# A change to a kernel

A Trainium2 kernel in raw Bass. Each change is traced through the code before it is run; then its result is given, and at the end why.

## The inputs

From the reference program:

~~~python
kernel_name = 'mk_xattn_ffn_d4_seqx_r8_77b4ba'
~~~

The reference program's inputs, by name, type and shape:

~~~text
x: float32 [16, 64, 512]
ctx_4096: float32 [16, 64, 512]
mask_1x1xSxS2_ff0: float32 [1, 1, 64, 64]
L0_xattn_Wq: float32 [64, 64]
L0_xattn_bq: float32 [64]
L0_xattn_Wk: float32 [64, 64]
L0_xattn_bk: float32 [64]
L0_xattn_Wv: float32 [64, 64]
L0_xattn_bv: float32 [64]
L0_xattn_Wo: float32 [64, 64]
L0_xattn_bo: float32 [64]
L0_ffn_A: float32 [8, 16, 512]
L0_ffn_B: float32 [8, 512, 16]
L0_ffn_Wr: float32 [8, 512]
L0_ffn_br: float32 [8]
L1_xattn_Wq: float32 [1536, 512]
L1_xattn_Wk: float32 [384, 512]
L1_xattn_Wv: float32 [384, 512]
L1_xattn_Wo: float32 [512, 1536]
L1_ffn_A: float32 [4, 16, 512]
L1_ffn_B: float32 [4, 512, 16]
L1_ffn_Wr: float32 [4, 512]
L2_xattn_q_proj_w: float32 [4096, 512]
L2_xattn_k_proj_w: float32 [1024, 512]
L2_xattn_v_proj_w: float32 [1024, 512]
L2_xattn_o_proj_w: float32 [512, 4096]
L2_xattn_q_norm_w: float32 [128]
L2_xattn_k_norm_w: float32 [128]
L2_ffn_W_base: float32 [512, 512]
L2_ffn_b_base: float32 [512]
L2_ffn_W_router: float32 [8, 512]
L2_ffn_b_router: float32 [8]
L2_ffn_lora_A: float32 [8, 512, 16]
L2_ffn_lora_B: float32 [8, 16, 512]
L3_xattn_Wq: float32 [512, 4096]
L3_xattn_Wk: float32 [512, 1024]
L3_xattn_Wv: float32 [512, 1024]
L3_xattn_Wo: float32 [4096, 512]
L3_xattn_q_norm_w: float32 [128]
L3_xattn_k_norm_w: float32 [128]
L3_ffn_weight_packed: int32 [4096, 32]
L3_ffn_weight_scales: float32 [4096]
L3_ffn_weight_zeros: float32 [4096]
L3_ffn_bias: float32 [512]
~~~

## The kernel

This version passes the check below. Parts that the changes do not touch are left out, as marked.

~~~python
from contextlib import ExitStack
import numpy as np
import concourse.bass as bass
from concourse import mybir
ALU = mybir.AluOpType
ACT = mybir.ActivationFunctionType
AX = mybir.AxisListType
F32 = mybir.dt.float32
F32R = mybir.dt.float32r
I32 = mybir.dt.int32
P = 128
D = 512
KD = D // P
B, S = 16, 64
T = B * S // P
HG = 4
NB = 2
# ... lines 18 to 26 left out
class Attention:
    def __init__(self, groups, d, tiles, norm_eps, masked, slot0, n0, c0):
        self.groups, self.d, self.tiles, self.norm_eps, self.masked = groups, d, tiles, norm_eps, masked
        self.slot0, self.n0, self.c0 = slot0, n0, c0
        self.keys = S * tiles
        self.scale = float(d) ** -0.5
        self.steps = groups * T
        self.end = n0 + self.steps
        self.cols = HG * d + 2 * d
        self.packed = HG * d == 3 * P
        self.o_chunks = 3 if self.packed else HG
# ... lines 38 to 44 left out
def build(nc, a):
    L1 = Attention(4, 96, 2, None, False, 1, START, 4)
    L2 = Attention(8, 128, 1, 1e-5, True, 0, L1.end, L1.c0 + CHUNKS * 4 + 4)
    L3 = Attention(8, 128, 2, 1e-6, False, 1, L2.end, L2.c0 + CHUNKS * 8 + 4)
# ... lines 49 to 55 left out
    with ExitStack() as ctx:
# ... lines 57 to 63 left out
        HTh, o_e = at("hT_hi", [P, KD, B, S, 2], F32R, o)
        HTl, o = at("hT_lo", [P, KD, B, S, 2], F32R, o_e)
        w_at = o
        WQh = [None, None]; WQl = [None, None]; WOh = [None, None]; WOl = [None, None]
        for s in range(2):
# ... lines 69 to 73 left out
            WOh[s], o = at(f"wo_hi{s}", [P, HG, D], F32R, o)
            WOl[s], o = at(f"wo_lo{s}", [P, HG, D], F32R, o)
# ... lines 76 to 81 left out
        mask, o = at("mask", [P, S], F32, o)
# ... lines 83 to 102 left out
        qkh = [None, None]; vh = [None] * 4; vl = [None] * 4
# ... lines 104 to 109 left out
        qT, o = at("qT", [P, HG * P], F32, o)
        kT, o = at("kT", [P, 2 * P], F32, o)
        for s in range(4):
            vh[s], o = at(f"v_hi{s}", [P, 2 * P], F32R, o)
            vl[s], o = at(f"v_lo{s}", [P, 2 * P], F32R, o)
# ... lines 115 to 118 left out
        pTh, o = at("pT_hi", [P, 4 * P], F32R, o)
        pTl, o = at("pT_lo", [P, 4 * P], F32R, o)
        oTh, o = at("oT_hi", [P, 4 * P], F32R, o)
        oTl, o = at("oT_lo", [P, 4 * P], F32R, o)
# ... lines 123 to 155 left out
        spread_of = [None, None]
        for s in range(2):
            spread_of[s], o = at(f"head_spread_of{s}", [P, P], F32R, o)
            rspread[s], o = at(f"rec_spread{s}", [P, D], F32, o)
        pair_of = [None] * 4
        for s in range(2):
            pair_of[s], o = at(f"prods{s}", [P, 2, D], F32, o)
        assert o <= nc.sbuf_usable_end
        ETs, o = at("head_spread_in", [P, T, P], F32, HT_at)
        for s in range(2, 4):
            pair_of[s], o = at(f"prods{s}", [P, 2, D], F32, o)
        assert o <= w_at
        qk_prod = [pair_of[t // 2][:, t % 2, :] for t in range(T)]
        o = work
        psumd = [None] * 4
        for s in range(4):
            psumd[s], o = at(f"prod_pair{s}", [P, D], F32, o)
        rec, o = at("rec_l0", [P, D], F32, o)
        rech, o = at("rec_hi", [P, D], F32R, o)
        recl, o = at("rec_lo", [P, D], F32R, o)
        ctxT, o = at("ctxT", [P, KD, B * S], F32, wo0_at)
        assert o == wo0_at + 4 * KD * B * S and o >= w_at + 4 * (W0 + 1) * D
        pv_prod = qk_prod[0:4] + [None] * 4
        for s in range(4, 8):
            pv_prod[s], o = at(f"pv_prod{s}", [P, D], F32, o)
        o0, o = at("o_l0", [P, D], F32, o)
        assert o <= w_at + 4 * (W0 + 1) * D + 4 * T * KW
        eh = HTh.ap().rearrange("p k b j s -> p (k b j s)").rearrange("p (w t) -> p w t", w=W0)
        el = HTl.ap().rearrange("p k b j s -> p (k b j s)").rearrange("p (w t) -> p w t", w=W0)
        ps = {}
        for name in ("q", "kv", "qT", "kT", "s", "pT", "oT", "y"):
            ps[name] = ctx.enter_context(nc.psum_tensor("ps_" + name, [P, 512], F32))
        sems = {}
        def sem(name):
            if name not in sems:
                sems[name] = ctx.enter_context(nc.semaphore(name))
            return sems[name]
        STEP = {
            "pe": ["kv_mm", "q_mm", "qkT_mm", "s_mm", "pT_mm", "av_mm", "y_mm"],
            "act": ["v_hi", "qT_ev", "exp", "pT_hi", "oT_hi", "squared"],
            "dve": ["v_lo", "hat", "hat_k", "kT_ev", "smax", "ssub", "ssum", "srec", "prob", "pT_lo", "oT_lo", "x_add", "sumsq", "meansq"],
            "pool": ["rnorm"],
        }
        block = ctx.enter_context(nc.Block())
        def prime(eng, who):
            for name in STEP[who]:
                eng.sem_inc(sem(name), START)
        def tile_of(H, k, t, s):
# ... lines 204 to 209 stand in the diff
            return ps["qT"] if t == 0 else ps[("y", "oT", "kT")[(t - 1) % 3]]
        def norm_bank(phase, t):
            if phase % 2:
                return ps[("q", "kv")[t % 2]]
            return ps[("s", "pT", "qT", "kT", "s", "pT", "s", "pT")[t]]
        @block.sync
        def _(sp):
            sp.dma_start(w0[:, :, :], a["w0"]).then_inc(sem("w0_in"), 16)
            sp.dma_start(b0[:, :], a["b0"]).then_inc(sem("b0_in"), 16)
            for h in range(T // 2):
                sp.dma_start(ctxn[:, 2 * h:2 * h + 2, :], a["ctx"][2 * h * P:2 * (h + 1) * P, :].rearrange("(t p) d -> p t d", p=P))\
                    .then_inc(sem(f"ctx_in{h}"), 16)
            sp.dma_start(E0[:, :, :], a["head_sum"]).then_inc(sem("e_in"), 16)
            sp.dma_start(ETs[:, :, :], a["head_spread"]).then_inc(sem("e_in"), 16)
            sp.dma_start(ident[:, :], a["ident"]).then_inc(sem("small_in"), 16)
            sp.dma_start(mask[0:S, :], a["mask"]).then_inc(sem("small_in"), 16)
            sp.dma_start(mask[S:P, :], a["mask"]).then_inc(sem("small_in"), 16)
            sp.dma_start(knorm[:, :], a["knorm"]).then_inc(sem("small_in"), 16)
            sp.dma_start(rb[0][:, :], a["f0_rb"].partition_broadcast(P)).then_inc(sem("small_in"), 16)
            sp.dma_start(rb[1][:, :], a["f2_rb"].partition_broadcast(P)).then_inc(sem("small_in"), 16)
            sp.dma_start(tri[:, :], a["tri"].partition_broadcast(P)).then_inc(sem("small_in"), 16)
            sp.dma_start(bias[:, :], a["f2_bias"].partition_broadcast(P)).then_inc(sem("small_in"), 16)
            sp.dma_start(wsc[:, :, :], a["scales"].rearrange("(t p) g -> p t g", p=P)).then_inc(sem("small_in"), 16)
            sp.dma_start(wze[:, :, :], a["zeros"].rearrange("(t p) g -> p t g", p=P)).then_inc(sem("small_in"), 16)
            def load(c, k, src):
                if k >= 2:
                    sp.wait_ge(sem("w_lo"), k - 1)
                rows, n = src.shape[0], src.shape[1]
                sp.dma_start(stage[c % 2][0:rows, 0:n], src).then_inc(sem(f"stage{c % 2}"), 16)
            def load_experts(f, src):
                for c in range(KD):
                    load(c, f.c0 + c, src[c])
            def load_group(l, g, name):
                for c in range(KD):
                    load(c, l.c0 + g * CHUNKS + c, a[name + "_qkv"][bass.ds(g, 1), c].rearrange("o p n -> (o p) n"))
                for c in range(2):
                    load(c, l.c0 + g * CHUNKS + KD + c,
                         a[name + "_o"][bass.ds(g, 1), :, c * STG:c * STG + l.o_cols(c)].rearrange("o p n -> (o p) n"))
            for c in range(2):
                load(c, F0.c0 + c, a["f0_ar"][c])
            sp.wait_ge(sem("e_lo"), W0 // 2)
            sp.wait_ge(sem("e_lo_odd"), W0 // 2)
            sp.dma_start(ctxT[:, :, :], a["ctxT"].rearrange("k p t -> p k t")).then_inc(sem("ctxT_in"), 16)
            for c in range(2, KD):
                load(c, F0.c0 + c, a["f0_ar"][c])
            sp.wait_ge(sem("x_l0"), T + 1)
            sp.dma_start(Bf[:, :], a["f0_b"]).then_inc(sem("ff_in"), 16)
            for g in range(0, L1.groups):
                load_group(L1, g, "l1")
            load_experts(F1, a["f1_ar"])
            sp.wait_ge(sem("x_add"), L1.end)
# ... lines 261 to 264 left out
            sp.wait_ge(sem("x_add"), L2.end)
# ... lines 266 to 270 left out
            sp.wait_ge(sem("y_mm"), L3.end - T)
# ... lines 272 to 277 left out
        def _(pe):
# ... lines 279 to 283 left out
            def passes(out, groups):
                n = len(groups)
                for k, (sh, sl, mh, ml) in enumerate(groups):
                    pe.matmul(out, sh, mh, start=(k == 0), stop=False)
                    pe.matmul(out, sh, ml, start=False, stop=False)
                    last = pe.matmul(out, sl, mh, start=False, stop=(k == n - 1))
                return last
            def norm_T(phase, t):
# ... lines 292 to 296 left out
                for k in range(KD):
                    last = pe.transpose(bank[:, k * P:(k + 1) * P], xn[t % 2][:, k * P:(k + 1) * P], ident[:, :])
                last.then_inc(sem("ln_T"), 1)
            def windowed_attention():
                banks = ("q", "kv", "s", "qT", "kT", "pT")
# ... lines 302 to 317 left out
                def head_sums(w, h, m):
# ... lines 319 to 321 left out
                    for e in range(2):
                        last = pe.matmul(ps[("y", "oT")[h]][:, :], E0[:, 2 * m + e, :], qk_prod[2 * m + e],
                                         start=(m + e == 0), stop=(m + e == T // 2))
                    last.then_inc(sem("sum_mm"), 1)
# ... lines 326 to 331 left out
                banks = ("q", "kv", "qT", "kT")
# ... lines 333 to 338 left out
                def windowsum(t, h, k):
# ... lines 340 to 345 left out
                    pe.matmul(ps[("s", "pT")[h]][:, :], ident[:, :], psumd[k % 3][:, :], start=(k == 0),
                              stop=(k == SUMS - 1), skip_group_check=True).then_inc(sem("windowsum_mm"), 1)
                def weight_sum():
                    for w in range(W0):
                        pe.wait_ge(sem(("e_lo", "e_lo_odd")[w % 2]), w // 2 + 1)
                        for part, last in ((eh, False), (el, w == W0 - 1)):
                            ins = pe.matmul(ps["oT"][:, :], ident_r[:, :], part[:, w, :],
                                            start=(w == 0 and part is eh), stop=last)
# ... lines 354 to 360 left out
                def out(t):
                    pe.wait_ge(sem("o_l0"), t + 3)
                    pe.wait_ge(sem("x_l0"), t + 1)
                    pe.matmul(ps["oT"][:, :], w0[:, 3, :], o0[:, :], start=True, stop=True).then_inc(sem("y_l0"), 1)
# ... lines 365 to 388 left out
                pe.matmul(ps["pT"][:, :], ident[:, :], psumd[2][:, :], start=False, stop=False, skip_group_check=True)
                pe.wait_ge(sem("last_pair"), 1)
                pe.matmul(ps["pT"][:, :], ident[:, :], psumd[3][:, :], start=False, stop=True, skip_group_check=True)\
# ... lines 392 to 396 left out
            def dequantised_T(k):
                pe.wait_ge(sem("wdq"), 2)
                bank = ps[("qT", "kT", "s", "pT")[k]]
                wk = wdq[:, :, :, :, :].rearrange("p t g j e -> p t (g j e)")
                for o_ in range(4):
                    last = pe.transpose(bank[:, o_ * P:(o_ + 1) * P], wk[:, o_, k * P:(k + 1) * P], ident[:, :])
                last.then_inc(sem("wdq_T"), 1)
            def experts(f, phase, index, x_done, part=None):
# ... lines 405 to 412 left out
                def low_rank(t):
                    if cols:
# ... lines 415 to 417 left out
                        passes(lr_bank(t, cols), products(t, slice(off, off + cols)))\
                            .then_inc(sem("lr_mm"), 1)
                def dense(t):
                    if off:
# ... lines 422 to 428 left out
                        passes(dense_bank(t)[:, :], products(t, slice(0, D))).then_inc(sem("dense_mm"), 1)
                def gates_T(h):
                    pe.wait_ge(sem("gated"), 2 * index + h + 1)
                    for j in range(4):
                        last = pe.transpose(ps[("qT", "kT")[h]][0:f.er, j * P:j * P + P],
                                            gated[:, 4 * h + j, 0:f.er], ident[:, :])
                    last.then_inc(sem("gT_mm"), 1)
                def expand(t):
# ... lines 437 to 439 left out
                    pe.matmul(ps[("oT", "y", "q", "kv")[t % 4]][:, :], gT[0:f.er, t, :], Bf[0:f.er, :],
# ... lines 441 to 480 left out
                    pe.wait_ge(sem("dense_add"), T)
                for t in range(4):
                    expand(t)
                gates_T(1)
                for t in range(4, T):
                    expand(t)
            def attention(l, phase, fill):
                d, cols = l.d, l.cols
                def project(n, t, slot, g):
                    if t == 0:
                        pe.wait_ge(sem("w_lo"), g * CHUNKS + (l.c0 + KD))
                    pe.wait_ge(sem("ln_lo"), (phase - 1) * T + t + 1)
                    pe.wait_ge(sem("v_lo"), n)
                    pe.wait_ge(sem("hat_k"), n)
                    for j in range(l.tiles):
                        if l.tiles == 2:
                            st_ = lambda H, k: H[:, k, 2 * t + j, :, :].rearrange("p j s -> p (j s)")
                        else:
                            st_ = lambda H, k: tile_of(H, k, t, 0)
                        last = passes(ps["kv"][:, j * 2 * d:(j + 1) * 2 * d],
                                      [(st_(HTh, k), st_(HTl, k), WQh[slot][:, k, HG * d:cols],
                                        WQl[slot][:, k, HG * d:cols]) for k in range(KD)])
                    last.then_inc(sem("kv_mm"), 1)
                    pe.wait_ge(sem("hat"), n)
                    passes(ps["q"][:, 0:HG * d],
                           [(tile_of(HTh, k, t, 1), tile_of(HTl, k, t, 1),
                             WQh[slot][:, k, 0:HG * d], WQl[slot][:, k, 0:HG * d])
                            for k in range(KD)]).then_inc(sem("q_mm"), 1)
                def transpose_qk(n):
                    pe.wait_ge(sem("hat"), n + 1)
                    pe.wait_ge(sem("qT_ev"), n)
                    pe.wait_ge(sem("kT_ev"), n)
                    hat = qkh_of(n)
                    for h in range(HG):
                        pe.transpose(ps["qT"][0:d, h * P:(h + 1) * P], hat[:, h * d:(h + 1) * d], ident[:, :])
                    for j in range(l.tiles):
                        last = pe.transpose(ps["kT"][0:d, j * P:(j + 1) * P],
                                            hat[:, (HG + j) * d:(HG + j + 1) * d], ident[:, :])
                    last.then_inc(sem("qkT_mm"), 1)
                def scores(n):
                    pe.wait_ge(sem("qT_ev"), n + 1)
                    pe.wait_ge(sem("kT_ev"), n + 1)
                    pe.wait_ge(sem("ssub"), n)
                    for hp in range(2):
                        for b in range(NB):
                            c = (hp * NB + b) * l.keys
                            last = pe.matmul(ps["s"][:, c:c + l.keys], qT[0:d, (b * 2 + hp) * P:(b * 2 + hp + 1) * P],
                                             kT[0:d, b * l.keys:(b + 1) * l.keys], start=True, stop=True)
                    last.then_inc(sem("s_mm"), 1)
# ... lines 530 to 535 stand in the diff
                                c = (hp * NB + b) * P
                                last = pe.transpose(ps["pT"][:, (b * 2 + hp) * P:(b * 2 + hp + 1) * P],
                                                    sc[:, c:c + P], ident[:, :])
                    else:
                        for hp in range(2):
                            last = pe.transpose(ps["pT"][:, hp * P:(hp + 1) * P], sc[:, hp * P:(hp + 1) * P],
                                                ident[:, :])
                    last.then_inc(sem("pT_mm"), 1)
                def values(n, v):
                    pe.wait_ge(sem("pT_lo"), n + 1)
                    pe.wait_ge(sem("v_lo"), n + 1)
                    pe.wait_ge(sem("oT_lo"), n)
                    if l.tiles == 2:
                        for b in range(NB):
                            c = slice(b * 2 * P, (b + 1) * 2 * P)
# ... lines 551 to 557 stand in the diff
                        pe.wait_ge(sem("w_lo"), g * CHUNKS + (l.c0 + CHUNKS))
                    pe.wait_ge(sem("oT_lo"), n + 1)
                    pe.wait_ge(sem("x_add"), n)
                    passes(ps["y"][:, :], [(oTh[:, h * P:(h + 1) * P], oTl[:, h * P:(h + 1) * P], WOh[slot][:, h, :], WOl[slot][:, h, :])
                                           for h in range(l.o_chunks)]).then_inc(sem("y_mm"), 1)
                slots = [(l.slot0 + h) % 2 for h in range(2)]
                n0 = l.n0
                qkh_of = lambda n: qkh[parity[0]]
                parity = [0]
                for t in range(4):
                    norm_T(phase, t)
                pe.wait_ge(sem("ctx_lo"), KD)
                project(n0, 0, slots[0], 0)
                for t in range(4, T):
                    norm_T(phase, t)
                transpose_qk(n0)
                project(n0 + 1, 1, slots[0], 0)
                pe.wait_ge(sem("ln_lo"), phase * T)
                scores(n0)
                last_i = l.groups // 2 - 1
                for i in range(0, l.groups // 2):
                    for s in range(2 * T):
                        n = i * (2 * T) + (n0 + s)
                        def full_step():
                            u = (s + 2) % (2 * T)
                            project(n + 2, u % T, slots[u // T], i * 2 + (s + 2) // T)
                            transpose_qk(n + 1)
                            transpose_p(n)
                            if s == 0:
                                if i > 0:
                                    project_out(n - 1, T - 1, slots[1], 0)
                            else:
                                project_out(n - 1, (s - 1) % T, slots[(s - 1) // T], i * 2 + (s - 1) // T)
                            scores(n + 1)
                            values(n, s % 4)
                        parity[0] = (s + 1) % 2
                        if s < 2 * T - 2:
                            full_step()
                            continue
                        if i < last_i:
                            full_step()
                        if i > last_i - 1:
                            if s == 2 * T - 2:
                                pe.wait_ge(sem("v_lo"), l.end)
                                pe.wait_ge(sem("hat"), l.end)
                                norm_T(phase + 1, 0)
                                norm_T(phase + 1, 1)
                                transpose_qk(n + 1)
                            project_out(n - 1, s - 1 - T, slots[1], i * 2 + 1)
# ... lines 607 to 616 left out
                project_out(l.end - 1, T - 1, slots[1], 0)
# ... lines 618 to 623 left out
            attention(L1, 2, ahead(F1, 3, 1, L1.end))
            experts(F1, 3, 1, L1.end)
            attention(L2, 4, ahead(F2, 5, 2, L2.end))
            experts(F2, 5, 2, L2.end)
            attention(L3, 6, ahead(None, 7, 3, L3.end))
            experts(None, 7, 3, L3.end)
        @block.scalar
        def _(act):
# ... lines 632 to 637 left out
            def copy(out, in_):
                return act.activation(out, in_, ACT.Copy)
            def cut_hi(c, k, out, rows, n, src_view=None):
# ... lines 641 to 644 left out
                copy(out, src).then_inc(sem("w_hi"), 1)
# ... lines 646 to 663 left out
            def norm_hi(phase, t):
                act.wait_ge(sem("ln_T"), (phase - 1) * T + t + 1)
                copy(HTh[:, :, 2 * t:2 * t + 2, :, 1], norm_bank(phase, t)[:, :].rearrange("p (k b j) -> p k b j", k=KD, b=NB))\
                    .then_inc(sem("ln_hi"), 1)
            def windowed_attention():
                act.wait_ge(sem("b0_in"), 16)
                for m in range(3 * T):
# ... lines 671 to 676 left out
                    act.activation(dst, ps[("q", "kv", "s", "qT", "kT", "pT")[m % 6]][:, :], ACT.Identity, bias=b0[:, j:j + 1])\
                        .then_inc(sem("l0_ev"), 1)
                act.wait_ge(sem("e_in"), 32)
                copy(ETr[:, :, :], ETs[:, :, :]).then_inc(sem("e_cast"), 1)
                def dots_out(w, h):
                    act.wait_ge(sem("sum_mm"), w * (T // 2) + (T // 2 + 4))
                    copy(row(dots, w + 1), ps[("y", "oT")[h]][:, :]).then_inc(sem("dots_ev"), 1)
# ... lines 684 to 687 left out
                copy(ident_r[:, :], ident[:, :]).then_inc(sem("e_cast"), 1)
                act.wait_ge(sem("e_cast"), 1)
                for i in range(0, W0 // 2):
                    for h in range(2):
                        w = i * 2 + h
                        act.wait_ge(sem("e_sub"), w + 1)
                        act.activation(row(dots, w + 1), row(dots, w + 1), ACT.Exp, scale=float(S // H0) ** -0.5)\
                            .then_inc(sem("e_exp"), 1)
                    for h in range(2):
                        w = i * 2 + h
                        act.wait_ge(sem("e_exp"), w + 1)
                        copy(row(eh, w), row(dots, w + 1)).then_inc(sem("e_hi"), 1)
                for i in range(0, T // 2):
                    for h in range(2):
                        t = i * 2 + h
                        act.wait_ge(sem("spread_mm"), t * W0 + W0)
                        copy(spread_of[h][:, :], row(ETr, t)).then_inc(sem("spread_of"), 1)
                        if h == 0:
# ... lines 706 to 708 left out
                            if i < 1:
                                copy(rech[:, :], rec[:, :]).then_inc(sem("rec_hi"), 1)
                        act.wait_ge(sem("rspread_mm"), t + 1)
                        act.wait_ge(sem("o_l0"), t + 1)
                        copy(rspread[h][:, :], ps["y"][:, :]).then_inc(sem("rspread_ev"), 1)
            def experts(f, phase, cuts):
                index = (phase - 1) // 2
                def low_rank(t):
                    act.wait_ge(sem("lr_mm"), index * T + max(t, 1) + 1)
                    copy(lr[:, t, 0:f.cols], lr_bank(t, f.cols)).then_inc(sem("lr_ev"), 1)
# ... lines 719 to 723 left out
                def gates_T(h):
                    act.wait_ge(sem("gT_mm"), 2 * index + h + 1)
                    copy(gT[0:f.er, 4 * h:4 * h + 4, :].rearrange("p t n -> p (t n)"),
                         ps[("qT", "kT")[h]][0:f.er, :]).then_inc(sem("gT_ev"), 1)
# ... lines 728 to 736 left out
                gate_exp(0)
                norm_hi(phase, 4)
                norm_hi(phase, 5)
                norm_x(phase, 6)
                norm_x(phase, 7)
                cut_some(1)
                for t in range(4, 6):
                    low_rank(t)
                    norm_hi(phase, t + 2)
                gates_T(0)
                cut_some(2)
                low_rank(6)
                low_rank(7)
                gate_exp(1)
                cut_some(3)
                gates_T(1)
                cut_some(4)
                norm_x(phase + 1, 0)
                norm_x(phase + 1, 1)
                for t in range(4):
                    norm_hi(phase + 1, t)
                    norm_x(phase + 1, t + 2)
            def dequantised_hi(k):
                act.wait_ge(sem("wdq_T"), k + 1)
                copy(WQh[1][:, k, 0:D], ps[("qT", "kT", "s", "pT")[k]][:, :]).then_inc(sem("wdq_hi"), 1)
            def attention(l, f, phase):
                d = l.d
                def v_and_squares(n, v):
                    act.wait_ge(sem("kv_mm"), n + 1)
                    act.wait_ge(sem("av_mm"), n - 3)
                    kv = ps["kv"][:, 0:l.tiles * 2 * d].rearrange("p (j c) -> p j c", j=l.tiles)
                    if l.norm_eps is not None:
                        act.wait_ge(sem("sumsq"), n - NORM0)
                        act.activation(sq[:, HG * d:(HG + l.tiles) * d].rearrange("p (j c) -> p j c", j=l.tiles),
                                       kv[:, :, 0:d], ACT.Square)
                    copy(vh[v][:, 0:l.tiles * d].rearrange("p (j c) -> p j c", j=l.tiles), kv[:, :, d:2 * d])\
                        .then_inc(sem("v_hi"), 1)
                    if l.norm_eps is not None:
                        act.wait_ge(sem("q_mm"), n + 1)
                        act.activation(sq[:, 0:HG * d], ps["q"][:, 0:HG * d], ACT.Square).then_inc(sem("squared"), 1)
                def qT_out(n):
                    act.wait_ge(sem("qkT_mm"), n + 1)
                    act.wait_ge(sem("s_mm"), n)
                    copy(qT[0:d, :].rearrange("p (b h q) -> p h b q", b=NB, h=HG),
                         ps["qT"][0:d, :].rearrange("p (h b q) -> p h b q", h=HG, b=NB)).then_inc(sem("qT_ev"), 1)
                def exps(n):
                    act.wait_ge(sem("ssub"), n + 1)
                    act.activation(sc[:, 0:4 * l.keys], sc[:, 0:4 * l.keys], ACT.Exp,
                                   scale=1.0 if l.masked else l.scale).then_inc(sem("exp"), 1)
# ... lines 786 to 805 stand in the diff
                    copy(by_head(oTh)[:, :, 0:3], from_batch(ps["oT"])[:, :, 0:3])
                    for c in range(3):
                        last = copy(oTh[d:P, c * P:(c + 1) * P].rearrange("p (b q) -> p b q", b=NB), tail_of(c))
                    last.then_inc(sem("oT_hi"), 1)
                def tail_of(c):
                    return ps["oT"][c * 32:(c + 1) * 32, :].rearrange("p (b h q) -> p h b q", b=NB, h=HG)[:, 3]
                slots = [(l.slot0 + h) % 2 for h in range(2)]
                n0 = l.n0
                v_and_squares(n0, 0)
                norm_hi(phase, 4)
                norm_x(phase, 6)
                norm_hi(phase, 5)
                norm_x(phase, 7)
                norm_hi(phase, 6)
                norm_hi(phase, 7)
                qT_out(n0)
                v_and_squares(n0 + 1, 1)
                last_i = l.groups // 2 - 1
                for i in range(0, l.groups // 2):
                    for s in range(2 * T):
                        n = i * (2 * T) + (n0 + s)
                        if s == 0:
                            if i > 0:
                                oT_out(n - 1)
                        else:
                            oT_out(n - 1)
                        exps(n)
                        if s >= 2 * T - 2:
                            if i < last_i:
                                v_and_squares(n + 2, (s + 2) % 4)
                            if s == 2 * T - 2:
                                if i > last_i - 1:
                                    norm_hi(phase + 1, 0)
                                    norm_hi(phase + 1, 1)
                        else:
                            v_and_squares(n + 2, (s + 2) % 4)
                        if s == 2 * T - 1:
                            if i < last_i:
                                qT_out(n + 1)
                        else:
                            qT_out(n + 1)
                        pT_out(n)
                        c = s % T - 1
                        if 0 <= c < CHUNKS:
                            slot = slots[(s // T + 1) % 2]
                            if s < T:
                                act.wait_ge(sem("y_mm"), n - 1)
                                cut_chunk(l, c, slot, i * 2 + 1)
                            else:
# ... lines 855 to 872 left out
                oT_out(l.end - 1)
# ... lines 874 to 879 left out
            def cut_ctx(c):
                act.wait_ge(sem("ctxT_in"), 16)
                copy(HTh[:, c, :, :, 0], ctxT[:, c, :].rearrange("p (b j) -> p b j", b=B)).then_inc(sem("ctx_hi"), 1)
# ... lines 883 to 908 left out
        def _(pool):
# ... lines 910 to 913 left out
            def sub(out, in0, in1):
                return pool.tensor_tensor(out, in0, in1, ALU.subtract)
            def cut_lo(c, k, out, hi, rows, n, src_view=None):
# ... lines 917 to 920 left out
                sub(out, src, hi.bitcast(F32)).then_inc(sem("w_lo"), 1)
# ... lines 922 to 934 left out
            def norm_rstd(phase, h):
                tt = slice(4 * h, 4 * h + 4)
# ... lines 937 to 945 left out
            def attention(l, f, phase):
                def norms(n):
                    k = HG + l.tiles
# ... lines 949 to 981 left out
            def add_bias(phase, tiles):
                for t in tiles:
# ... lines 984 to 987 left out
            for i in range(0, W0 // 2):
                pool.wait_ge(sem("e_hi"), i * 2 + 1)
                sub(row(el, i * 2), row(dots, i * 2 + 1), row(eh, i * 2).bitcast(F32)).then_inc(sem("e_lo"), 1)
# ... lines 991 to 995 left out
            def pairs(first, end):
                for i in range(first, end):
# ... lines 998 to 1010 left out
            def cut_ctx(c):
                pool.wait_ge(sem("ctx_hi"), c + 1)
                sub(HTl[:, c, :, :, 0], ctxT[:, c, :].rearrange("p (b j) -> p b j", b=B),
# ... lines 1014 to 1043 left out
        def _(dve):
# ... lines 1045 to 1053 left out
            def sub(out, in0, in1):
                return dve.tensor_tensor(out, in0, in1, ALU.subtract)
# ... lines 1056 to 1061 left out
            def norm_lo(phase, t):
                dve.wait_ge(sem("ln_hi"), (phase - 1) * T + t + 1)
                sub(HTl[:, :, 2 * t:2 * t + 2, :, 1], norm_bank(phase, t)[:, :].rearrange("p (k b j) -> p k b j", k=KD, b=NB),
                    HTh[:, :, 2 * t:2 * t + 2, :, 1].bitcast(F32)).then_inc(sem("ln_lo"), 1)
            def windowed_attention():
# ... lines 1067 to 1071 left out
                def v_out(t):
                    dve.wait_ge(sem("l0_mm"), 2 * t + 2)
                    dve.tensor_scalar(V0[:, t, PAD0:PAD0 + D], ps[("q", "kv", "s", "qT", "kT", "pT")[(2 * t + 1) % 6]][:, :],
# ... lines 1075 to 1105 left out
                def products(w, m):
                    dve.wait_ge(sem("sum_mm"), w * (T // 2) + (m + 1))
                    tt = slice(2 * m, 2 * m + 2)
# ... lines 1109 to 1124 left out
                for w in range(0, W0, 2):
                    sub(dots[:, w + 1:w + 3, :], dots[:, w + 1:w + 3, :],
                        mx0[:, :].unsqueeze(1).to_broadcast([P, 2, D])).then_inc(sem("e_sub"), 2)
                for w in range(1, W0, 2):
                    dve.wait_ge(sem("e_hi"), w + 1)
                    sub(el[:, w, :], dots[:, w + 1, :], eh[:, w, :].bitcast(F32)).then_inc(sem("e_lo_odd"), 1)
                banks = ("q", "kv", "qT", "kT")
# ... lines 1132 to 1138 left out
                def over_sum(t, h):
# ... lines 1140 to 1142 left out
                    dve.tensor_tensor(o0[:, :], ps[("s", "pT")[h]][:, :], rspread[h][:, :], ALU.mult)\
                        .then_inc(sem("o_l0"), 1)
                def x_update(t):
                    dve.wait_ge(sem("y_l0"), t + 2)
                    dve.scalar_tensor_tensor(row(X, t), ps["oT"][:, :], b0[:, 3:4], row(X, t), ALU.add, ALU.add)\
# ... lines 1148 to 1151 left out
                def tile(t, h, first=False):
                    for u in range(W0):
                        weighted(t, u)
                        if u == 7 and not first:
                            over_sum(t - 1, 1 - h)
                        elif u == 12 and not first:
                            x_update(t - 1)
                        elif u == 14 and not first:
                            stats_l0(t - 1)
                        elif u == 6 and first:
                            dve.wait_ge(sem("e_sum"), 1)
                            dve.reciprocal(rec[:, :], ps["oT"][:, :]).then_inc(sem("rec"), 1)
                            dve.wait_ge(sem("rec_hi"), 1)
                            sub(recl[:, :], rec[:, :], rech[:, :].bitcast(F32)).then_inc(sem("rec_lo"), 1)
                tile(0, 0, first=True)
# ... lines 1167 to 1183 left out
            def gating(f, index, h, meanwhile=lambda: None):
                e = f.e
                tt = slice(4 * h, 4 * h + 4)
# ... lines 1187 to 1198 left out
                if index == 0:
                    link(dve.tensor_reduce(r1, zv, AX.X, ALU.max))
                    sub(zv, zv, over_e(zr)).then_inc(sem("gate_in"), 1)
# ... lines 1202 to 1206 left out
                elif index == 1:
                    link(dve.tensor_reduce(r1, logits, AX.X, ALU.max))
                    sub(zv, logits, over_e(zr)).then_inc(sem("gate_in"), 1)
# ... lines 1210 to 1238 left out
            def dense_add(n_dense, tiles):
                for t in tiles:
# ... lines 1241 to 1244 left out
            def experts(f, phase):
                index = (phase - 1) // 2
                dense = (lambda *tiles: dense_add(0, tiles)) if f.dense else (lambda *tiles: None)
                def x_update(t):
                    dve.wait_ge(sem("ff_mm"), index * T + t + 1)
                    dve.tensor_tensor(X[:, t, :], X[:, t, :], ps[("oT", "y", "q", "kv")[t % 4]][:, :], ALU.add)\
# ... lines 1251 to 1290 left out
            def attention(l, norm_w, phase, dequantise=None):
                d, keys = l.d, l.keys
                nq = HG + l.tiles
                def v_rest(n, v):
                    dve.wait_ge(sem("v_hi"), n + 1)
                    kv = ps["kv"][:, 0:l.tiles * 2 * d].rearrange("p (j c) -> p j c", j=l.tiles)
                    sub(vl[v][:, 0:l.tiles * d].rearrange("p (j c) -> p j c", j=l.tiles), kv[:, :, d:2 * d],
                        vh[v][:, 0:l.tiles * d].rearrange("p (j c) -> p j c", j=l.tiles).bitcast(F32))\
# ... lines 1299 to 1308 left out
                    dve.tensor_scalar(ms[:, 0:nq], ss[:, 0:nq], 1.0 / d, l.norm_eps, ALU.mult, ALU.add)\
                        .then_inc(sem("meansq"), 1)
                def hats(n, p):
                    dve.wait_ge(sem("kv_mm"), n + 1)
                    dve.wait_ge(sem("q_mm"), n + 1)
                    dve.wait_ge(sem("qkT_mm"), n - 1)
                    kv = ps["kv"][:, 0:l.tiles * 2 * d].rearrange("p (j c) -> p j c", j=l.tiles)[:, :, 0:d]
                    k_out = qkh[p][:, HG * d:nq * d].rearrange("p (j c) -> p j c", j=l.tiles)
                    if l.norm_eps is None:
                        dve.tensor_copy(k_out, kv).then_inc(sem("hat_k"), 1)
                        dve.tensor_copy(qkh[p][:, 0:HG * d], ps["q"][:, 0:HG * d]).then_inc(sem("hat"), 1)
                    else:
                        dve.wait_ge(sem("rnorm"), n - NORM0 + 1)
                        dve.tensor_tensor(k_out, kv, rs[:, HG:nq].unsqueeze(2).to_broadcast([P, l.tiles, d]), ALU.mult)\
                            .then_inc(sem("hat_k"), 1)
                        dve.tensor_tensor(qkh[p][:, 0:HG * d].rearrange("p (h c) -> p h c", h=HG),
                                          ps["q"][:, 0:HG * d].rearrange("p (h c) -> p h c", h=HG),
                                          rs[:, 0:HG].unsqueeze(2).to_broadcast([P, HG, d]), ALU.mult)\
                            .then_inc(sem("hat"), 1)
                def kT_out(n):
                    dve.wait_ge(sem("qkT_mm"), n + 1)
                    dve.wait_ge(sem("s_mm"), n)
                    src = ps["kT"][0:d, 0:l.tiles * P]
                    if norm_w is None:
                        dve.tensor_copy(kT[0:d, 0:l.tiles * P], src).then_inc(sem("kT_ev"), 1)
                    else:
                        dve.tensor_scalar(kT[0:d, 0:l.tiles * P], src, norm_w, None, ALU.mult).then_inc(sem("kT_ev"), 1)
                s3 = sc[:, 0:4 * keys].rearrange("p (g k) -> p g k", g=4)
                p3 = ps["s"][:, 0:4 * keys].rearrange("p (g k) -> p g k", g=4)
                over_k = lambda v: v[:, :].unsqueeze(2).to_broadcast([P, 4, keys])
                def score_rest(n):
                    dve.wait_ge(sem("s_mm"), n + 1)
                    dve.wait_ge(sem("pT_mm"), n)
                    if l.masked:
                        dve.scalar_tensor_tensor(s3, p3, l.scale, mask[:, :].unsqueeze(1).to_broadcast([P, 4, keys]),
                                                 ALU.mult, ALU.add).then_inc(sem("masked"), 1)
                        dve.wait_ge(sem("masked"), n - l.n0 + 1)
                        src = s3
                    else:
                        src = p3
                    dve.tensor_reduce(smx[:, :], src, AX.X, ALU.max).then_inc(sem("smax"), 1)
                    dve.wait_ge(sem("smax"), n + 1)
                    sub(s3, src, over_k(smx)).then_inc(sem("ssub"), 1)
                def probs(n):
                    dve.wait_ge(sem("exp"), n + 1)
                    dve.tensor_reduce(ssum[:, :], s3, AX.X, ALU.add).then_inc(sem("ssum"), 1)
                    dve.wait_ge(sem("ssum"), n + 1)
                    dve.reciprocal(srec[:, :], ssum[:, :]).then_inc(sem("srec"), 1)
                    dve.wait_ge(sem("srec"), n + 1)
# ... lines 1358 to 1375 stand in the diff
                    sub(by_head(oTl)[:, :, 0:3], from_batch(ps["oT"])[:, :, 0:3], by_head(oTh)[:, :, 0:3].bitcast(F32))
                    for c in range(3):
                        out, hi = [v[d:P, c * P:(c + 1) * P].rearrange("p (b q) -> p b q", b=NB) for v in (oTl, oTh)]
                        last = sub(out, tail_of(c), hi.bitcast(F32))
                    last.then_inc(sem("oT_lo"), 1)
                def tail_of(c):
                    return ps["oT"][c * 32:(c + 1) * 32, :].rearrange("p (b h q) -> p h b q", b=NB, h=HG)[:, 3]
                def x_update(n, t):
# ... lines 1384 to 1393 stand in the diff
                    if k == 0:
                        norm_lo(phase, 4)
                        norm_lo(phase, 5)
                    hats(n0 + k, k)
                    if k == 0:
                        norm_lo(phase, 6)
                        norm_lo(phase, 7)
                        kT_out(n0)
                last_i = l.groups // 2 - 1
                for i in range(0, l.groups // 2):
                    for s in range(2 * T):
                        n = i * (2 * T) + (n0 + s)
                        score_rest(n)
                        if s == 0:
                            if i > 0:
                                oT_rest(n - 1)
                        else:
                            oT_rest(n - 1)
                        probs(n)
                        def full_step():
                            v_rest(n + 2, (s + 2) % 4)
                            sum_squares(n + 2)
                            kT_out(n + 1)
                            pT_rest(n)
                            hats(n + 2, s % 2)
                            if s == 0:
                                if i > 0:
                                    x_update(n - 1, T - 1)
                            else:
                                x_update(n - 1, (s - 1) % T)
                        def x_stats():
                            dve.wait_ge(sem("x_add"), n0 + (l.groups - 2) * T + s)
                            stats(s - 1 - T)
                        if s < 2 * T - 2:
                            full_step()
                            if s > T:
                                if i > last_i - 1:
                                    x_stats()
                                    if s == 2 * T - 4:
                                        mean_var(phase + 1, 0)
                                    if dequantise and T + 2 <= s < T + 5:
                                        dequantise(2 * (s - T - 2))
                                        dequantise(2 * (s - T - 2) + 1)
                            continue
                        if i < last_i:
                            full_step()
                        if i > last_i - 1:
                            if s == 2 * T - 2:
                                kT_out(n + 1)
# ... lines 1443 to 1451 left out
                oT_rest(l.end - 1)
# ... lines 1453 to 1455 left out
                x_update(l.end - 1, T - 1)
                dve.wait_ge(sem("x_add"), l.end)
                stats(T - 1)
                mean_var(phase + 1, 1)
            def dequantised_lo(k):
                dve.wait_ge(sem("wdq_hi"), k + 1)
                sub(WQl[1][:, k, 0:D], ps[("qT", "kT", "s", "pT")[k]][:, :], WQh[1][:, k, 0:D].bitcast(F32))\
# ... lines 1463 to 1500 left out
def kernel(**inputs):
# ... lines 1502 to 1505 left out
    def pair_rows(w):
        out = np.zeros((P, P), w.dtype)
        out[:S, :S] = w.T
        out[S:, S:] = w.T
        return out
    def group_qkv(wq, wk, wv, groups, d):
        q = wq.reshape(KD, P, groups, HG * d).transpose(2, 0, 1, 3)
# ... lines 1513 to 1515 left out
    def group_out(wo, groups, d):
        w = wo.reshape(groups, HG, d, D)
        if HG * d == 3 * P:
# ... lines 1519 to 1527 left out
    arrays = {
        "x": v["x"].reshape(B * S, D),
        "ctx": v["ctx_4096"].reshape(B * S, D),
        "ctxT": np.ascontiguousarray(v["ctx_4096"].reshape(B * S, D).T.reshape(KD, P, B * S)),
        "mask": v["mask_1x1xSxS2_ff0"].reshape(S, S),
# ... lines 1533 to 1567 left out
    aps["out"] = nc.dram_tensor("out_x", (B * S, D), F32, kind="ExternalOutput").ap()
    build(nc, aps)
    r = run_bass_kernel_spmd(nc, [feeds], core_ids=[0])
    return r.results[0]["out_x"].reshape(B, S, D)
~~~

## The check

Each version is built for the chip and then run in the instruction-level simulator with its race detector on. The run must end, and the outputs must be finite and agree with the reference within bounds. A version can fail by a data race, a semaphore race, a deadlock, NaN or inf, wrong values, a read of memory that it has not written, or a refusal by the build. The simulator fills memory that was never written with NaN and refuses most reads of bytes that still belong to an earlier tile.

## Change 1, to the kernel above

~~~diff
--- before.py
+++ after.py
@@ -204,6 +204,8 @@
             return H[:, k, 2 * t:2 * t + 2, :, s].rearrange("p b j -> p (b j)")
         def row(t3, i):
             return t3[:, bass.ds(i, 1), :].rearrange("p a b -> p (a b)")
+        def batch_oT(b):
+            return ps["oT"][:, 0:2 * P] if b == 0 else ps["pT"][:, 2 * P:4 * P]
         def lr_bank(t, cols):
             return ps["kT"][:, 256 * t:256 * t + cols] if t < 2 else ps[("s", "pT")[t % 2]][:, 0:cols]
         def dense_bank(t):
@@ -530,6 +532,8 @@
                 def transpose_p(n):
                     pe.wait_ge(sem("prob"), n + 1)
                     pe.wait_ge(sem("pT_lo"), n)
+                    if l.tiles == 1:
+                        pe.wait_ge(sem("oT_lo"), n)
                     if l.tiles == 2:
                         for b in range(NB):
                             for hp in range(2):
@@ -551,7 +555,11 @@
                             last = passes(ps["oT"][0:d, c], [(vh[v][:, b * d:(b + 1) * d], vl[v][:, b * d:(b + 1) * d],
                                                               pTh[:, c], pTl[:, c])])
                     else:
-                        last = passes(ps["oT"][0:d, :], [(vh[v][:, 0:d], vl[v][:, 0:d], pTh[:, :], pTl[:, :])])
+                        for st_, mv_, first, end in ((vh, pTh, True, False), (vh, pTl, False, False),
+                                                     (vl, pTh, False, True)):
+                            for b in range(NB):
+                                r = slice(b * S, (b + 1) * S)
+                                last = pe.matmul(batch_oT(b), st_[v][r, 0:d], mv_[r, 0:2 * P], start=first, stop=end)
                     last.then_inc(sem("av_mm"), 1)
                 def project_out(n, t, slot, g):
                     if t == 0:
@@ -786,20 +794,18 @@
                 def pT_out(n):
                     act.wait_ge(sem("pT_mm"), n + 1)
                     act.wait_ge(sem("av_mm"), n)
-                    if l.tiles == 2:
-                        copy(pTh[:, :], ps["pT"][:, :]).then_inc(sem("pT_hi"), 1)
-                    else:
-                        for b in range(NB):
-                            last = copy(pTh[b * S:(b + 1) * S, b * 2 * P:(b + 1) * 2 * P],
-                                        block_of(b))
-                        last.then_inc(sem("pT_hi"), 1)
-                def block_of(b):
-                    return ps["pT"][b * S:(b + 1) * S, 0:2 * P]
+                    n_p = l.tiles * 2 * P
+                    copy(pTh[:, 0:n_p], ps["pT"][:, 0:n_p]).then_inc(sem("pT_hi"), 1)
                 by_head = lambda v: v[0:d, :].rearrange("p (h b q) -> p b h q", h=HG, b=NB)
                 from_batch = lambda v: v[0:d, :].rearrange("p (b h q) -> p b h q", b=NB, h=HG)
                 def oT_out(n):
                     act.wait_ge(sem("av_mm"), n + 1)
                     act.wait_ge(sem("y_mm"), n)
+                    if l.tiles == 1:
+                        for b in range(NB):
+                            last = copy(by_head(oTh)[:, b], batch_oT(b).rearrange("p (h q) -> p h q", h=HG))
+                        last.then_inc(sem("oT_hi"), 1)
+                        return
                     if not l.packed:
                         copy(by_head(oTh), from_batch(ps["oT"])).then_inc(sem("oT_hi"), 1)
                         return
@@ -1358,18 +1364,18 @@
                     dve.tensor_tensor(s3, s3, over_k(srec), ALU.mult).then_inc(sem("prob"), 1)
                 def pT_rest(n):
                     dve.wait_ge(sem("pT_hi"), n + 1)
-                    if l.tiles == 2:
-                        sub(pTl[:, :], ps["pT"][:, :], pTh[:, :].bitcast(F32)).then_inc(sem("pT_lo"), 1)
-                    else:
-                        for b in range(NB):
-                            c = slice(b * 2 * P, (b + 1) * 2 * P)
-                            r = slice(b * S, (b + 1) * S)
-                            last = sub(pTl[r, c], ps["pT"][r, 0:2 * P], pTh[r, c].bitcast(F32))
-                        last.then_inc(sem("pT_lo"), 1)
+                    n_p = l.tiles * 2 * P
+                    sub(pTl[:, 0:n_p], ps["pT"][:, 0:n_p], pTh[:, 0:n_p].bitcast(F32)).then_inc(sem("pT_lo"), 1)
                 by_head = lambda v: v[0:d, :].rearrange("p (h b q) -> p b h q", h=HG, b=NB)
                 from_batch = lambda v: v[0:d, :].rearrange("p (b h q) -> p b h q", b=NB, h=HG)
                 def oT_rest(n):
                     dve.wait_ge(sem("oT_hi"), n + 1)
+                    if l.tiles == 1:
+                        for b in range(NB):
+                            last = sub(by_head(oTl)[:, b], batch_oT(b).rearrange("p (h q) -> p h q", h=HG),
+                                       by_head(oTh)[:, b].bitcast(F32))
+                        last.then_inc(sem("oT_lo"), 1)
+                        return
                     if not l.packed:
                         sub(by_head(oTl), from_batch(ps["oT"]), by_head(oTh).bitcast(F32)).then_inc(sem("oT_lo"), 1)
                         return
@@ -1384,10 +1390,6 @@
                     dve.wait_ge(sem("y_mm"), n + 1)
                     dve.tensor_tensor(X[:, t, :], X[:, t, :], ps["y"][:, :], ALU.add).then_inc(sem("x_add"), 1)
                 n0 = l.n0
-                if l.tiles == 1:
-                    for v in (pTh, pTl):
-                        for b in range(NB):
-                            dve.memset(v[b * S:(b + 1) * S, (1 - b) * 2 * P:(2 - b) * 2 * P].bitcast(F32), 0.0)
                 for k in range(2):
                     v_rest(n0 + k, k)
                     sum_squares(n0 + k)
~~~

### Trace

1. Hunks in order.
   - Hunk 1 adds `batch_oT(b)`: PSUM oT columns 0:256 for b=0, PSUM pT columns 256:512 for b=1.
   - Hunk 2 adds a wait `oT_lo >= n` in `transpose_p` when `l.tiles == 1` (only L2).
   - Hunk 3 replaces three K=128 matmuls of N=512 by six K=64 matmuls of N=256, into banks oT and pT.
   - Hunk 4 (scalar) makes `pT_out` one copy of `n_p` columns and gives `oT_out` an L2 path with two copies.
   - Hunk 5 (vector) does the same for `pT_rest` and `oT_rest`.
   - Hunk 6 removes the memsets of the off-diagonal blocks of pTh and pTl.

2. Layout of the probabilities. In L2 keys=64, so scores sit at `c = (hp * NB + b) * 64`. `transpose_p` takes `sc[:, hp*128:(hp+1)*128]`. PSUM row b*64+k, column hp*128+p therefore holds batch b, key k, and query slot p of head pair hp. The slots come from `qT` laid out as (b h q), so the 256 columns are (h q) with h 0..3. Row block `r = slice(b*S,(b+1)*S)` of columns 0:256 is exactly batch b. The V rows of a tile are also (b, j), so `st_[v][r, 0:d]` matches. Each product is [128, (h q)] for its own batch.

3. Do the six matmuls form the same sum? The order is vh·pTh (start), vh·pTl, vl·pTh (stop), each for b=0 and then b=1. These are the products of `passes` with the same operands. The zero blocks contributed nothing before, so the mathematics is unchanged. `vh` and `vl` are lists indexed by v, while `pTh` and `pTl` are tensors; the indexing fits.

4. Row tiles. b=0 reads partitions 0:64 and b=1 reads 64:128, legal start partitions for a K=64 tile. Both operands share the start. The PSUM page of the Trainium skill warns that two TensorE writes from different row tiles into one bank can collide. Here b=0 goes only to oT and b=1 only to pT, so the pair never shares a bank. The output has 128 partitions and 256 fp32, which is 1 KiB of a 2 KiB bank.

5. Accumulation bits. `start=first` at b=1 clears the bits of the whole pT bank. The transposed probabilities in columns 0:256 keep their data, and no sum is open there. The first b=1 matmul overwrites 256:512 and the next two add. Between them PE issues only b=0 work in bank oT. The next transpose into pT comes in a later step, after the group has closed.

6. Does PE write pT while another engine reads it? `values(n)` waits `pT_lo >= n+1`. That increment comes from `pT_rest(n)`, which waited `pT_hi >= n+1` from `pT_out(n)`. Both readers of columns 0:256 have finished before the b=1 write.

7. Does `transpose_p(n+1)` overwrite or collide with the b=1 read? The new wait asks `oT_lo >= n+1`, reached by the last sub of `oT_rest(n)`, which waited `oT_hi >= n+1` from the second copy of `oT_out(n)`. First trip, n = L2.n0: the wait asks for n0, reached at L1's last `oT_rest`. Middle trip, n0+5: it asks for n0+5, from `oT_rest(n0+4)`. At s=0 of a later i the DVE still runs `oT_rest(n-1)`, so that count is met too.

8. Can the added wait deadlock? In step n PE waits for `oT_rest(n-1)`. That needs `av_mm >= n` (values(n-1), issued in PE step n-1) and `y_mm >= n-1` (project_out(n-2), the same step). Before it on DVE stands `score_rest(n)`, needing scores(n) from PE step n-1 and `pT_mm >= n` from transpose_p(n-1). All are earlier on PE. `prob >= n+1` already comes after `oT_rest(n-1)` on DVE, so no new cycle appears.

9. Scalar against vector on bank pT. `oT_out(n)` waits `av_mm >= n+1`, which lies behind `pT_lo >= n+1`, so `pT_rest(n)` is over. `oT_rest(n)` waits for `oT_hi`. `pT_out(n+1)` waits `pT_mm >= n+2`, behind `oT_lo >= n+1`. No two engines touch the bank together in the steady loop.

10. Reuse of pTh, pTl, oTh, oTl. `pT_out` keeps `av_mm >= n`, so the previous matmuls have read pTh and pTl. `oT_out` keeps `y_mm >= n`. The semaphore increments sit on the last instruction; matmuls complete in order, and the skill gives ScalarE and VectorE strict FIFO queues. Increments per step remain one each for `pT_hi`, `pT_lo`, `oT_hi`, `oT_lo` and `av_mm`.

11. Removed memsets. Does anything still read the off-diagonal zeros? L2's reads are `mv_[r, 0:2*P]`, and `pT_out` and `pT_rest` write all 128 partitions of columns 0:256. L3 has tiles=2, n_p=512, and writes everything before reading it. The memsets carried no increment, so no wait is orphaned.

12. Views. `by_head(oTh)[:, b]` is [128, 4, 64] with head stride 128, offset b*64. `batch_oT(b)` rearranged is [128, 4, 64], and d=128 matches its partition count. The column for (h, b, q) is h*128+b*64+q, as `project_out` reads in blocks of `h * P`. Each sub has one PSUM and one SBUF input, all start at partition 0, and writes are 4-byte. F32R outputs are produced by rounding copies and subs as before.

13. Entry to L2. `norm_T(4, t)` uses pT for t=1, 5, 7. The new writes to 256:512 come after `pT_lo >= n0+1`, later on both reading engines than `norm_hi` and `norm_lo`. The bank is quiet.

14. Exit from L2. Bank pT now stays live until `oT_rest(L2.end-1)`, instead of `pT_rest`. `project_out(l.end-1, ...)` waits `oT_lo >= l.end`, so PE writes issued after it are safe, such as `lr_bank(3)` or `dequantised_T(3)` in pT. `norm_bank(5, t)` is q or kv, `lr_bank(0..1)` is kT, and `dense_bank` is qT, y, oT or kT: none is pT. Whether the left-out tail (607 to 616) or the `fill` issues `dequantised_T(3)` or `low_rank(3)` between the last `values` and that `project_out` cannot be seen. No printed line does so.

15. Weighing. Layout, bits, bank exclusivity and progress all close on printed lines. The riskiest new access is the b=1 product parked in `ps["pT"][:, 256:512]` beside the next transposes. It is closed by `pe.wait_ge(sem("oT_lo"), n)` in `transpose_p` and, at the tail, by the same semaphore in `project_out`. The residue is an unseen early user of bank pT at the end of L2, which would show as a data race. The forecast is a pass.

Verdict before the run: it passes the check (chance of passing: 77 in 100).

### Result

The version passed the check. It also gave the right result on a Trainium2 chip.

## Why change 1 passed

A near version failed with a data race:

~~~text
PsumBankConflict: PSUM bank conflict (core 0): PE WRITE(ps_kT) and the earlier Activation READ(ps_kT) both use PSUM bank 3, partitions 0-31, and nothing orders them: the earlier instruction is Activation instruction #488 and engine PE is only synchronized with Activation instructions through #486.
Prior Instruction I-16001 : ACT Activation out=[dt.float32r@oT_hi_102_set+64:[[512, 128], [128, 4], [1, 64]]] in=[dt.float32@ps_kT_set+256:[[512, 128], [1, 256]], 0, 1, 0] func=ActivationFunctionType.Copy  update:S[oT_hi]++1
[cut]
~~~

From that version to this one:

~~~diff
--- before.py
+++ after.py
@@ -206,5 +206,5 @@
             return t3[:, bass.ds(i, 1), :].rearrange("p a b -> p (a b)")
         def batch_oT(b):
-            return ps["oT"][:, 0:2 * P] if b == 0 else ps["kT"][:, 2 * P:4 * P]
+            return ps["oT"][:, 0:2 * P] if b == 0 else ps["pT"][:, 2 * P:4 * P]
         def lr_bank(t, cols):
             return ps["kT"][:, 256 * t:256 * t + cols] if t < 2 else ps[("s", "pT")[t % 2]][:, 0:cols]
@@ -533,4 +533,6 @@
                     pe.wait_ge(sem("prob"), n + 1)
                     pe.wait_ge(sem("pT_lo"), n)
+                    if l.tiles == 1:
+                        pe.wait_ge(sem("oT_lo"), n)
                     if l.tiles == 2:
                         for b in range(NB):
~~~

The riskiest access is the b=1 product parked in `ps["pT"][:, 2 * P:4 * P]`. ScalarE and VectorE read it in `oT_out` and `oT_rest`, while PE goes on to the next step. PE next writes that bank in `transpose_p(n+1)`, where the added `pe.wait_ge(sem("oT_lo"), n)` asks for n+1. That increment is on the last sub of `oT_rest(n)`, which itself waited for `oT_hi`. Both readers are therefore done. Before the b=1 write, `pT_lo >= n+1` in `values` closes the reads of columns 0:256.

The near version parked the product in `ps["kT"]`. The message shows Activation #488 reading ps_kT from column 256 with `update:S[oT_hi]`: the b=1 copy. PE's write is not named by instruction; likely it is `transpose_qk`, first in the next step after `project`. It waits on `hat`, `qT_ev` and `kT_ev`, none of which covers `oT_out(n)`. PE was synchronized only through #486, likely `pT_out(n)`, known through `pT_lo`.

The rule is from the message and the PSUM skill page: two engines on one bank and quadrant need an order, even at different columns. Bank pT without the new wait is not run; `prob >= n+1` already follows `oT_rest(n-1)` in VectorE's queue.

The trace in hindsight. The forecast was right. Step 7 decided it: the bank is rewritten only behind `oT_lo`, with the right counts at n0 and n0+5. Steps 6 and 9 close the other pairs on bank pT, and step 4 keeps the two row tiles in separate banks. Step 14 rested on left-out lines, 607 to 616 and the `fill`, and said so. The simulator's pass settles that doubt for the checker: no unordered early user of bank pT turned up at the end of L2. The chip run gave the right result, which is consistent with this.

To carry over. When a matmul result is moved into spare columns of a PSUM bank that has another use, find the next PE write to any column of that bank and check that its waits cover the last ScalarE and VectorE read of the parked result.
